# A change to a kernel

A Trainium2 kernel in raw Bass. Each change is traced through the code before it is run; then its result is given, and at the end why.

## The inputs

From the reference program:

~~~python
kernel_name = 'mk_xattn_seq_d4_seqx_r4_67b0c2'
~~~

The reference program's inputs, by name, type and shape:

~~~text
x: float32 [32, 128, 1024]
ctx_4096: float32 [32, 128, 1024]
mask_Bx1x4096_ff1: float32 [32, 1, 1024]
L0_xattn_W_in: float32 [384, 128]
L0_xattn_b_in: float32 [384]
L0_xattn_W_out: float32 [128, 128]
L0_xattn_b_out: float32 [128]
L1_xattn_W_in: float32 [384, 128]
L1_xattn_b_in: float32 [384]
L1_xattn_W_out: float32 [128, 128]
L1_xattn_b_out: float32 [128]
L2_xattn_W1: float32 [6, 6]
L2_xattn_g1: float32 [6]
L2_xattn_b1: float32 [6]
L2_xattn_W2: float32 [3, 6]
L2_xattn_g2: float32 [3]
L2_xattn_b2: float32 [3]
L2_xattn_W3: float32 [1, 3]
L2_xattn_g3: float32 [1]
L2_xattn_b3: float32 [1]
L3_xattn_W_in: float32 [384, 128]
L3_xattn_b_in: float32 [384]
L3_xattn_W_out: float32 [128, 128]
L3_xattn_b_out: float32 [128]
~~~

## The kernel

This version passes the check below. Parts that the changes do not touch are left out, as marked.

~~~python
import itertools
from contextlib import ExitStack
import numpy as np
import concourse.bass as bass
from concourse import mybir
F32 = mybir.dt.float32
BF16 = mybir.dt.bfloat16
U16 = mybir.dt.uint16
ALU = mybir.AluOpType
ACT = mybir.ActivationFunctionType
AX = mybir.AxisListType
N, C, T = 32, 128, 1024
H, DH, CHUNK = 8, 16, 64
NT = T // 128
K, KP = 30, 32
ROUNDS = KP // 8
EPS = 1e-5
TINY = 1e-20
NEG_BIG = -3.0e38
SIGN_SCALE, SIGN_TIE = 2.0 ** 80, 1e-30
LAYERS = 3
KEY_BUFS = 3
BPB = 2
# ... lines 24 to 26 left out
PAIRS = T // (2 * CHUNK)
BSTEPS = LAYERS * PAIRS
STEPS = BPB * BSTEPS
PASSES = BPB * LAYERS
TILES = BPB * NT
SPAN = STEPS // TILES
HALF = T // 2
# ... lines 34 to 40 left out
LINKS = 7
TABLE_LINKS, SELECT_LINKS, R2_LINKS = 4, 3, 3
LOW_AT, TABLE_AT, HIGH_AT, OWN_AT = 4, 5, 11, 12
# ... lines 44 to 54 stand in the diff
def real(i, r, per):
    return not isinstance(i, int) or 0 <= i * per + r < BODY * per
def uses_of_step(i, s):
    uses = []
    u, w = s // BSTEPS, s // PAIRS
    if real(i, s, STEPS):
        for h in XX_AT.get(s % BSTEPS, ()):
# ... lines 62 to 84 left out
def use_parity(i, use):
    name, rel, h = use
    at = (1 if not isinstance(i, int) else i) * (BPB if name == "xx" else PASSES) + rel
# ... lines 88 to 101 left out
START = 1
def start_counts(pool, counts):
    for count in counts:
        pool.sem_inc(count, START)
def attention_and_neighbours(nc, dram, keep):
    with ExitStack() as es:
        def sb(name, shape, dt=F32):
            return es.enter_context(nc.sbuf_tensor(name, shape, dt))
        def ps(name, shape, dt=F32):
            return es.enter_context(nc.psum_tensor(name, shape, dt))
        counts = []
        def sem(name):
            counts.append(es.enter_context(nc.semaphore(name)))
            return counts[-1]
# ... lines 116 to 119 left out
        neg3 = sb("neg3", [64, 1])
        half_neg = sb("half_neg", [128, 128])
# ... lines 122 to 125 left out
        pow_half = sb("pow_half", [128, 1])
        iota_p = sb("iota_p", [128, 1])
# ... lines 128 to 139 left out
        v_b = sb("v_b", [128, 2, 16, 128])
# ... lines 141 to 159 left out
        iota8 = sb("iota8", [128, 8], BF16)
        turns = sb("turns", [128, 2])
# ... lines 162 to 167 left out
        rel = sb("rel", [128, 3, NT, GROUPS])
        own = sb("own", [128, 3, NT, GROUPS])
# ... lines 170 to 176 stand in the diff
        signs = sb("signs", [128, 2, NF])
        angle = sb("angle", [128, 2, NF])
        hot, ratio, base = low_all, apart[:, 0:2, :], sqr[:, 0:2, :]
        across, turn, left_half = r2[:, 0, :], r2[:, 1, :], good[:, 0, :]
        PJ = ps("PJ", [128, 2, 512])
        PD = ps("PD", [128, 512])
        G = ps("G", [128, 512])
# ... lines 184 to 189 stand in the diff
        x_in = [sem(f"x_in{u}") for u in range(BPB)]
        mask_in = [sem(f"mask_in{u}") for u in range(BPB)]
# ... lines 192 to 211 left out
        o_ready = sem("o_ready")
# ... lines 213 to 242 left out
        r2_step = sem("r2_step")
        r2_ready = sem("r2_ready")
        good_ready = sem("good_ready")
        legs_ready = sem("legs_ready")
        sides_ready = sem("sides_ready")
# ... lines 248 to 253 left out
        ratio_ready = sem("ratio_ready")
        angle_ready = sem("angle_ready")
# ... lines 256 to 264 stand in the diff
        def landed(eng, arrivals, i, u):
            eng.wait_ge(arrivals[u % BPB], START + (i + u // BPB + 1) * 16)
# ... lines 267 to 280 left out
        def lagging(i, s, at):
            v, rest_of = divmod(s - BSTEPS - at, BSTEPS)
            return v if rest_of == 0 and real(i, v, BPB) else None
# ... lines 284 to 288 left out
        def alone(eng):
            eng.sem_inc(passed, 1)
        block = es.enter_context(nc.Block())
        @block.sync
        def _(sp):
# ... lines 294 to 350 left out
            def step(i, s):
# ... lines 352 to 386 left out
                if v is not None:
# ... lines 388 to 393 left out
                    if more(i, v):
                        sp.dma_start(mask[:, v % BPB, :], dram["mask"][b + BPB].broadcast_to([128, T])).then_inc(mask_in[v % BPB], 16)
# ... lines 396 to 398 left out
                v = lagging(i, s, OWN_AT)
                if v is not None:
                    b = i * BPB + v
                    sp.wait_ge(apart_ready, START + b)
                    alone(sp)
                    mine = dram["ctx"][b].rearrange("c (t q g) -> c q t g", q=4, g=GROUPS)
# ... lines 405 to 420 stand in the diff
            sp.wait_ge(y3_out, START + N * 16)
            sp.wait_ge(nbr_out, START + N * 16)
        @block.tensor
        def _(pe):
# ... lines 425 to 429 left out
            def squares(i, ub, h):
# ... lines 431 to 433 left out
                pe.matmul(bank, half_neg[:, :], sq[:, h * HALF:(h + 1) * HALF], start=True, stop=True).then_inc(pj_ready, 1)
            def projection(i, name, pw, h):
# ... lines 436 to 444 left out
                for m in range(8):
                    t0 = (8 * h + m) * CHUNK
                    for e in range(2):
                        last = pe.matmul(bank[64 * e:64 * e + 64, m * 64:(m + 1) * 64], ctx[:, pu % BPB, t0:t0 + CHUNK],
                                         w_v[:, e, :, :], start=True, stop=True)
                last.then_inc(pj_ready, 1)
            def fetch(i, v, t, e):
# ... lines 452 to 456 left out
                for g in range(GROUPS // 2):
                    col = (e * (GROUPS // 2) + g) * 128
                    for part in range(3):
                        last = pe.matmul(G[:, g * 24:(g + 1) * 24], hot[:, t % 2, col:col + 128], table[:, v % BPB, part, :],
                                         start=(part == 0), stop=(part == 2))
                last.then_inc(fetched, 1)
            def projected(i, r):
                h = (r % PAIRS) // 4
                bank = claim(i, ("y", r // PAIRS, h))
                pe.wait_ge(o_ready, START + i * STEPS + r + 1)
                pe.matmul(bank, w_out[:, (r // PAIRS) % LAYERS, :], o_t[:, (r // 4) % 2, :], start=True, stop=True).then_inc(pj_ready, 1)
            def step(i, s):
                u, w, p = s // BSTEPS, s // PAIRS, s % PAIRS
                if real(i, s, STEPS):
# ... lines 471 to 480 left out
                    for cols in (slice(0, 256), slice(256, 512)):
                        for ch in range(2):
                            here = slice(toks + ch * CHUNK, toks + (ch + 1) * CHUNK)
                            last = pe.matmul(bank[64 * ch:64 * ch + 64, cols], q_t[:, w % 2, here], k_bd[:, s // 2 % KEY_BUFS, s % 2 * 2 + ch, cols],
# ... lines 485 to 500 left out
                if real(i, r, STEPS):
                    pe.wait_ge(normed, START + i * STEPS + r + 1)
                    pe.wait_ge(pt_ready, START + i * STEPS + r)
                    for m in range(4):
                        last = pe.transpose(PT[:, m * 128:(m + 1) * 128], prob[:, r % 4, m * 128:(m + 1) * 128], ident[:, :])
                    last.then_inc(transposed, 1)
                r = s - LAG_PV
                if real(i, r, STEPS):
                    pe.wait_ge(pt_ready, START + i * STEPS + r + 1)
                    pe.wait_ge(o_ready, START + i * STEPS + r)
                    for ch in range(2):
                        for g in range(4):
                            last = pe.matmul(OP[32 * g:32 * g + 32, r % 2, ch * CHUNK:(ch + 1) * CHUNK],
                                             v_b[:, (r // PAIRS) % 2, 2 * (r % PAIRS) + ch, 32 * g:32 * g + 32],
                                             prob_t[:, r % 2, g * 128 + ch * CHUNK:g * 128 + (ch + 1) * CHUNK],
                                             start=True, stop=True)
                    last.then_inc(pv_ready, 1)
                r = s - LAG_O
                if real(i, r, STEPS) and r % 4 == 3:
                    projected(i, r)
                for e in range(2):
# ... lines 522 to 527 stand in the diff
                else:
                    projection(0, name, rel, h)
            all_steps(pe, step)
        @block.scalar
        def _(act):
            act.wait_ge(consts_in, START + 16 * NCONST)
            act.wait_ge(zeroed, START + 2)
            act.activation(k_bias[:, :], b_in[:, :, 1], ACT.Identity, scale=DH ** -0.5).then_inc(bias_ready, 1)
# ... lines 536 to 550 left out
            def projection(i, name, pw, h):
                done = at_least(i, START + i * STEPS + PAIRS * (pw - 1), START)
# ... lines 553 to 563 left out
                for e in range(2):
                    src = bank[64 * e:64 * e + 64, :].rearrange("p (m d) -> p m d", d=DH)
                    dst = v_b[64 * e:64 * e + 64, pw % 2, 8 * h:8 * h + 8, :].rearrange("p m (g e d) -> p (m g) e d", g=4, e=2)[:, :, e, :]
                    last = act.activation(dst, src, ACT.Identity)
# ... lines 568 to 574 left out
            def step(i, s):
# ... lines 576 to 604 left out
                if real(i, s, STEPS):
# ... lines 606 to 608 left out
                    for g in range(8):
                        last = act.activation(prob[:, s % 4, g * CHUNK:(g + 1) * CHUNK], SC[:, s % 2, g * CHUNK:(g + 1) * CHUNK], ACT.Exp,
# ... lines 611 to 625 left out
                if real(i, r, STEPS) and r % PAIRS == PAIRS - 1 and place(r)[0] < 2:
                    jj, uu = place(r)
                    act.wait_ge(rstd_ready, START + i * 2 * BPB + 2 * uu + jj + 1)
                    act.activation(xb[:, uu % BPB, :], y_b[:, y_half(r // PAIRS), :], ACT.Identity, scale=rstd[:, jj, 1:2], bias=rstd[:, jj, 2:3]).then_inc(applied[jj], 1)
                for e in range(2):
                    at = lagging_tile(i, s, FETCH_AT + e)
                    if at is not None:
# ... lines 633 to 635 left out
                        act.activation(picked[:, at[1] % 2, e * HALF_G:(e + 1) * HALF_G], G[:, 0:HALF_G], ACT.Identity).then_inc(picked_ready, 1)
# ... lines 637 to 640 left out
                at = lagging_tile(i, s, SELECT_AT)
                if at is not None and at[1] + 2 < NT:
                    load_low(i, at[0], at[1] + 2)
                v = lagging(i, s, SQUARE_REL_AT)
                if v is not None:
                    act.wait_ge(apart_ready, START + i * BPB + v + 1)
                    act.activation(sqr[:, :, :], apart[:, :, :], ACT.Square).then_inc(sqr_ready, 1)
                v = lagging(i, s, ROOT_AT)
# ... lines 649 to 661 stand in the diff
                    act.wait_ge(sign_step, START + b + 1)
                    act.activation(left_half, signs[:, 0, :], ACT.Identity, scale=-float(np.pi / 4), bias=turns[:, 1:2]).then_inc(signs_ready, 1)
# ... lines 664 to 670 stand in the diff
                if name == "xx":
                    squares(0, rel, h)
# ... lines 673 to 678 stand in the diff
            pool.memset(v_b[:, 0, :, :], 0.0).then_inc(zeroed, 1)
            pool.memset(v_b[:, 1, :, :], 0.0).then_inc(zeroed, 1)
            pool.memset(k_bd[:, :, :, :], 0.0).then_inc(zeroed, 1)
            pool.wait_ge(consts_in, START + 16 * NCONST)
            def split_row(i, ub, part, prior):
                row = dist_row[:, ub % BPB, :]
                if prior is None:
# ... lines 686 to 689 left out
                if part == 0:
# ... lines 691 to 695 left out
                    last = pool.tensor_copy(row[0:96, :], vrow[0:96, :])
                if part == 1:
                    last = pool.tensor_tensor(rest[0:96, :], vrow[0:96, :], row[0:96, :], ALU.subtract)
                if part == 2:
                    last = pool.tensor_copy(row[32:64, :], rest[32:64, :])
                if part == 3:
                    last = pool.tensor_copy(row[64:96, :], rest[64:96, :])
                if part == 4:
                    last = pool.tensor_tensor(rest[64:96, :], rest[64:96, :], row[64:96, :], ALU.subtract)
# ... lines 705 to 780 left out
            def select(i, v, t):
# ... lines 782 to 796 left out
                pool.tensor_tensor(rel[:, :, t, :].rearrange("p c g -> p g c"), view[:, :, 0, :], view[:, :, 1, :], ALU.add).then_inc(selected, 1)
            def features(i, s):
                v = lagging(i, s, APART_AT)
                if v is not None:
# ... lines 801 to 803 left out
                    pool.tensor_tensor(apart[:, :, :], rel[:, :, :, :].rearrange("p c t g -> p c (t g)"),
                                       own[:, :, :, :].rearrange("p c t g -> p c (t g)"), ALU.subtract).then_inc(apart_ready, 1)
                v = lagging(i, s, R2_AT)
                if v is not None:
                    b = i * BPB + v
                    pool.wait_ge(sqr_ready, START + b + 1)
# ... lines 810 to 819 stand in the diff
                if v is not None:
                    b = i * BPB + v
                    pool.wait_ge(good_ready, START + b + 1)
                    pool.wait_ge(r2_ready, START + b + 1)
                    alone(pool)
                    pool.tensor_tensor(across, apart[:, 0, :], good[:, 1, :], ALU.mult)
                    pool.tensor_tensor(legs[:, :, :], apart[:, 1:3, :], good[:, :, :], ALU.mult).then_inc(legs_ready, 1)
                v = lagging(i, s, TURN_AT)
                if v is not None:
                    b = i * BPB + v
                    pool.wait_ge(signs_ready, START + b + 1)
                    pool.tensor_tensor(turn, left_half, signs[:, 1, :], ALU.mult).then_inc(turn_ready, 1)
                v = lagging(i, s, RATIO_AT)
                if v is not None:
                    b = i * BPB + v
                    pool.wait_ge(inverse_ready, START + b + 1)
                    pool.tensor_tensor(ratio[:, :, :], legs[:, :, :], base[:, :, :], ALU.mult).then_inc(ratio_ready, 1)
                v = lagging(i, s, SPH_AT)
                if v is not None:
                    b = i * BPB + v
                    pool.wait_ge(angle_ready, START + b + 1)
                    pool.wait_ge(turn_ready, START + b + 1)
# ... lines 842 to 847 stand in the diff
        @block.vector
        def _(dve):
            dve.wait_ge(consts_in, START + 16 * NCONST)
            def mask_rows(i, ub):
                dve.wait_ge(by_chunk_in[ub % BPB], START + (i + ub // BPB + 1) * 32)
                dve.wait_ge(scored, at_least(i, START + i * STEPS + BSTEPS * (ub - 1), START))
                dve.tensor_scalar(mask_row[:, ub % BPB, :], by_chunk[:, :], 0.0, neg3[:, 0:1], ALU.is_le, ALU.mult).then_inc(mask_row_ready, 1)
            def neighbours(i, r):
# ... lines 856 to 862 left out
                def after(what):
                    for p, group in enumerate(TOP_PARTS):
                        if what in group.split():
                            dve.wait_ge(top_step, START + counted_before(p, group.split().index(what) + 1))
                            alone(dve)
                for at, op in enumerate(TOP_PARTS[part].split()):
# ... lines 869 to 887 left out
                    else:
# ... lines 889 to 891 left out
                        last = dve.max_index(nbr[:, uu % BPB, t, k * 8:(k + 1) * 8], best, row)
                        if op == "i3":
                            last.then_inc(topped, 1)
            def step(i, s):
# ... lines 896 to 931 left out
                at = lagging_tile(i, s, HOT_AT)
# ... lines 933 to 943 left out
            def indices(i, v):
                b = i * BPB + v
                n = 0
                def link(ins):
                    nonlocal n
                    n += 1
                    ins.then_inc(low_step, 1)
                    dve.wait_ge(low_step, START + b * 2 + n)
                    alone(dve)
# ... lines 953 to 960 left out
                dve.tensor_copy(high[:, :, :], high_u[:, :].unsqueeze(2).to_broadcast([128, NF, 2])).then_inc(high_pair, 1)
# ... lines 962 to 965 left out
ROWS, PIECES = 3 * N, 2 * K
LOADS = (0, 4, 12, 20, K)
PARTS_S = 4
SHARE = N * NT // PARTS_S
# ... lines 970 to 978 stand in the diff
        def ps(name, shape, dt=F32):
            return es.enter_context(nc.psum_tensor(name, shape, dt))
        def sem(name):
            return es.enter_context(nc.semaphore(name))
        S = sb("sph_rows", [128, 4, K, NF])
# ... lines 984 to 987 left out
        v1 = sb("v1", [128, 6, 3])
# ... lines 989 to 998 left out
        g1c = sb("g1c", [ROWS, 2])
        b1c = sb("b1c", [ROWS, 2])
        g2c = sb("g2c", [ROWS, 1])
        b2c = sb("b2c", [ROWS, 1])
        L1 = sb("L1", [ROWS, 2, 3, N])
# ... lines 1004 to 1010 stand in the diff
        mean = sb("mean", [128, 2])
        off = sb("off", [128, 2])
        var = sb("var", [128, 2])
        var_eps = sb("var_eps", [128, 2])
        inv = sb("inv", [128, 2])
        gain = [sb(f"gain{n}", [128, w]) for n, w in ((1, 2), (2, 1), (3, 1))]
        shift = [sb(f"shift{n}", [128, w]) for n, w in ((1, 2), (2, 1), (3, 1))]
        top = sb("top", [128, N * NT])
        total = sb("total", [128, N * NT])
        Z = ps("Z", [128, BANKS, 512])
        SUM = ps("SUM", [128, 512])
        par_in = sem("par_in")
        sph_in = [sem(f"sph_in{x}") for x in range(len(LOADS) - 1)]
        serial = sem("serial")
# ... lines 1025 to 1031 stand in the diff
        z2_ready = sem("z2_ready")
        z2_kept = sem("z2_kept")
        h2_ready = sem("h2_ready")
        z3_ready = sem("z3_ready")
        z3_kept = sem("z3_kept")
        z3_seen = sem("z3_seen")
# ... lines 1038 to 1043 left out
        def wait(eng, name):
            eng.wait_ge(serial, SERIAL.index(name) + 1)
        def mark(ins):
            ins.then_inc(serial, 1)
        at = dict(zip([name for name, _ in BN_ROW], itertools.accumulate([width for _, width in BN_ROW], initial=0)))
# ... lines 1049 to 1052 left out
        delta, blocks, chan = [tables[0:ROWS, edge[j]:edge[j + 1]] for j in range(3)]
        even = tables[:, edge[3]:edge[4]]
# ... lines 1055 to 1063 left out
        PAIRS_K = K // 2
        @block.sync
        def _(sp):
            sp.dma_start(row[:, :], dram["bn_row"].broadcast_to([128, row.shape[1]])).then_inc(par_in, 16)
            sp.dma_start(tables[:, :], dram["bn_tables"]).then_inc(par_in, 16)
            for x, (k0, k1) in enumerate(zip(LOADS, LOADS[1:])):
                for c in range(3):
                    src = dram["sph"][c].rearrange("n (q k) f -> n q k f", q=4)[:, :, k0:k1, :]
                    sp.dma_start(S[N * c:N * (c + 1), :, k0:k1, :], src).then_inc(sph_in[x], 16)
            sp.wait_ge(par_in, 16 * 2)
        @block.tensor
        def _(pe):
            pe.wait_ge(par_in, 16 * 2)
            wait(pe, "weights")
            def first_layer(x, half, bank):
                pe.matmul(Z[0:ROWS, bank, :], L1[:, half, :, :].rearrange("p j b -> p (j b)"), piece(x), start=True, stop=True).then_inc(z1_ready, 1)
            def across(n, rows, width):
                mean_of = blocks if rows == ROWS else even
                wait(pe, f"local{n}")
# ... lines 1083 to 1101 stand in the diff
                w = x - 2
                if w >= 0:
                    pe.wait_ge(h1_ready, w + 1)
                    if w >= 3:
                        pe.wait_ge(z2_kept, w - 2)
                    for half in range(2):
                        last = pe.matmul(Z[0:ROWS, 4 + w % 3, :], L2[:, half, :, :].rearrange("p o b -> p (o b)"), h1[:, w % 3, half, :],
                                         start=(half == 0), stop=(half == 1))
                    last.then_inc(z2_ready, 1)
            across(2, ROWS, 1)
            for m in range(PAIRS_K):
                pe.wait_ge(h2_ready, m + 1)
                if m < BANKS:
                    pe.wait_ge(z2_kept, PIECES)
                else:
                    pe.wait_ge(z3_kept, m - BANKS + 1)
                for q in range(4):
                    last = pe.matmul(Z[:, m % BANKS, :], L3[:, q, :, :].rearrange("p r b -> p (r b)"), pair(m)[:, q, :], start=(q == 0), stop=(q == 3))
                last.then_inc(z3_ready, 1)
            across(3, 128, 1)
        @block.gpsimd
        def _(pool):
            pool.memset(minus_half[:, :], -0.5).then_inc(plink, 1)
            pool.wait_ge(plink, 1)
            for n, (rows, width) in enumerate(((ROWS, 2), (ROWS, 1), (128, 1))):
                wait(pool, f"var{n + 1}")
                pool.tensor_scalar(var_eps[0:rows, 0:width], var[0:rows, 0:width], 1.0, EPS, ALU.mult, ALU.add).then_inc(plink, 1)
                pool.wait_ge(plink, n + 2)
                mark(pool.tensor_tensor(inv[0:rows, 0:width], var_eps[0:rows, 0:width], minus_half[0:rows, 0:width], ALU.pow))
        @block.scalar
        def _(act):
            wait(act, "gain1")
            for x in range(PIECES + 3):
                if x < PIECES:
# ... lines 1136 to 1142 stand in the diff
                if w >= 0:
                    act.wait_ge(z2_seen, w + 1)
                    act.activation(piece(w), Z[0:ROWS, 4 + w % 3, :], ACT.Identity).then_inc(z2_kept, 1)
            wait(act, "gain2")
            for m in range(PAIRS_K + 2):
                if m < PAIRS_K:
                    act.activation(pair(m), pair(m), ACT.Identity, scale=gain[1][0:ROWS, 0:1], bias=shift[1][0:ROWS, 0:1]).then_inc(u2_ready, 1)
                w = m - 2
                if w >= 0:
                    act.wait_ge(z3_ready, w + 1)
                    act.activation(kept(w), Z[:, w % BANKS, :], ACT.Identity).then_inc(z3_kept, 1)
            wait(act, "gain3")
            act.wait_ge(z3_turned, PAIRS_K)
# ... lines 1156 to 1166 left out
        def _(dve):
            n = 0
            def link(ins):
                nonlocal n
                n += 1
                ins.then_inc(dlink, 1)
                dve.wait_ge(dlink, n)
# ... lines 1174 to 1179 left out
            def own_block(dst, spread, src):
                wide = list(spread.shape)
                mine = chan
                for _ in range(len(wide) - 2):
                    mine = mine.unsqueeze(1)
                link(dve.tensor_tensor(spread, src, mine.to_broadcast(wide), ALU.mult))
                link(dve.tensor_reduce(dst, spread, AX.X, ALU.add))
# ... lines 1187 to 1193 left out
            wide = [ROWS, 6, N]
            dve.tensor_tensor(L1[:, :, :, :].rearrange("p h j b -> p (h j) b"), delta.unsqueeze(1).to_broadcast(wide),
                              v1c[:, :].unsqueeze(2).to_broadcast(wide), ALU.mult)
            wide = [ROWS, 3, N]
            for half in range(2):
                dve.tensor_tensor(L2[:, half, :, :], delta.unsqueeze(1).to_broadcast(wide),
                                  w2c[:, :, half].unsqueeze(2).to_broadcast(wide), ALU.mult)
# ... lines 1201 to 1211 stand in the diff
                mark(last)
                wait(dve, f"mean{which}")
                at = (slice(0, rows), slice(0, width))
                link(dve.tensor_copy(mean[at], SUM[0:rows, 0:width]))
                link(dve.tensor_tensor(off[at], mv[0:rows, 0:width, 0], mean[at], ALU.subtract))
                link(dve.tensor_tensor(off[at], off[at], off[at], ALU.mult))
# ... lines 1218 to 1228 stand in the diff
                    dve.wait_ge(z2_ready, w + 1)
                    dve.bn_stats(st2[:, 0, w, :], Z[0:ROWS, 4 + w % 3, :]).then_inc(z2_seen, 1)
                if x < PIECES:
                    dve.wait_ge(u1_ready, 2 * x + 2)
                    u1 = h1[:, x % 3, :, :].rearrange("p h c -> p (h c)")
                    dve.scalar_tensor_tensor(u1, u1, SLOPE, u1, ALU.mult, ALU.max).then_inc(h1_ready, 1)
            norm(2, st2, ROWS, 1, g2c[:, :], b2c[:, :])
            for m in range(PAIRS_K + 2):
                if m < PAIRS_K:
                    dve.wait_ge(u2_ready, m + 1)
                    dve.scalar_tensor_tensor(pair(m), pair(m), SLOPE, pair(m), ALU.mult, ALU.max).then_inc(h2_ready, 1)
                w = m - 2
                if w >= 0:
                    dve.wait_ge(z3_kept, w + 1)
                    dve.bn_stats(st3[:, 0, w, :], kept(w)).then_inc(z3_seen, 1)
# ... lines 1244 to 1259 left out
DM_BANKS = 4
QG = NT // 2 * GROUPS
def neighbour_sum(nc, dram, keep):
    with ExitStack() as es:
        def sb(name, shape, dt=F32):
            return es.enter_context(nc.sbuf_tensor(name, shape, dt))
        def ps(name, shape, dt=F32):
            return es.enter_context(nc.psum_tensor(name, shape, dt))
        counts = []
        def sem(name):
            counts.append(es.enter_context(nc.semaphore(name)))
            return counts[-1]
# ... lines 1272 to 1297 left out
        DM = ps("DM", [128, DM_BANKS, 512])
        XT = ps("XT", [128, 2, 512])
        AG = ps("AG", [128, 2, 512])
# ... lines 1301 to 1516 left out
        def _(dve):
# ... lines 1518 to 1520 left out
                def link(ins):
                    nonlocal n
                    n += 1
                    ins.then_inc(dstep, 1)
                    dve.wait_ge(dstep, START + b(D_STEPS, n))
# ... lines 1526 to 1561 left out
            def read_sum(b, u, hh):
                dve.wait_ge(summed, START + b(2, hh + 1))
                half = slice(hh * HALF, (hh + 1) * HALF)
# ... lines 1565 to 1603 left out
            moments_of(counter(BODY_D - 1, BPD - 1), BPD - 1)
D_STEPS = 3
# ... lines 1606 to 1611 stand in the diff
        neighbour_sum(nc, dram, keep)
def high_bits(a):
    return (np.asarray(a, np.float32).view(np.uint32) >> 16).astype(np.uint16)
def widened(bits):
    return (np.asarray(bits).astype(np.uint32) << 16).view(np.float32)
def constants():
    out = {"ident": np.eye(128, dtype=np.float32)}
# ... lines 1619 to 1625 left out
    left, parts = np.float32(-1e9), []
# ... lines 1627 to 1629 left out
    assert left == 0
    out["neg3"] = np.zeros((64, 1), np.float32)
# ... lines 1632 to 1637 stand in the diff
    tables = np.zeros((128, sum(BN_TABLES)), np.float32)
    rows = np.eye(3, dtype=np.float32)
    tables[0:ROWS] = np.concatenate([np.tile(np.eye(N, dtype=np.float32), (3, 1)), np.kron(rows, np.full((N, N), 1.0 / N, np.float32)),
                                     np.repeat(rows, N, axis=0), np.full((ROWS, 128), 1.0 / 128, np.float32)], axis=1)
# ... lines 1642 to 1647 left out
def kernel(**inputs):
# ... lines 1649 to 1651 left out
    arrays, dram = {}, {}
    def given(name, a):
        a = np.ascontiguousarray(a)
        arrays[f"in_{name}"] = a
        return nc.dram_tensor(f"in_{name}", a.shape, mybir.dt.from_np(a.dtype), kind="ExternalInput").ap()
# ... lines 1657 to 1665 left out
        dram[name] = given(name, a)
# ... lines 1667 to 1669 left out
    dram["nbr"] = nc.dram_tensor("nbr_scratch", (N, 128, NT * KP), U16, kind="Internal").ap()
    dram["low"] = nc.dram_tensor("low_scratch", (N, NT, GROUPS * 128), BF16, kind="Internal").ap()
    dram["sph"] = [nc.dram_tensor(f"sph_scratch{c}", (N, 128, NF), F32, kind="Internal").ap() for c in range(3)]
    dram["x2"] = nc.dram_tensor("x2_scratch", (N, C, T), F32, kind="Internal").ap()
# ... lines 1674 to 1678 left out
~~~

## The check

Each version is built for the chip and then run in the instruction-level simulator with its race detector on. The run must end, and the outputs must be finite and agree with the reference within bounds. A version can fail by a data race, a semaphore race, a deadlock, NaN or inf, wrong values, a read of memory that it has not written, or a refusal by the build. The simulator fills memory that was never written with NaN and refuses most reads of bytes that still belong to an earlier tile.

## Change 1, to the kernel above

~~~diff
--- before.py
+++ after.py
@@ -44,11 +44,15 @@
 LOW_OUT_AT, LOW_IN_AT = 5, 6
 HOT_AT, FETCH_AT, SELECT_AT = 8, 10, 12
 APART_AT, SQUARE_REL_AT, R2_AT, ROOT_AT, LEGS_AT, ACROSS_AT, BASE_AT, INVERSE_AT = 34, 35, 36, 38, 39, 41, 42, 43
-RATIO_AT, ANGLE_AT, TURN_AT, SPH_AT, SPH_OUT_AT = 44, 44, 45, 46, 47
-TAIL = SPH_OUT_AT + 1
+RATIO_AT, ANGLE_AT, TURN_AT, SPH_AT, SPH_OUT_AT = 44, 44, 44, 45, 46
+RHO_OUT_AT, TYPICAL_AT, CENTRE_AT, GRAM_AT = 39, 42, 46, 47
+TAIL = GRAM_AT + 1
 GROUPS = 32
 NF = NT * GROUPS
 HALF_G = GROUPS // 2 * 24
+STRIPS, STRIP = NF // 32, 32
+GRAM = 3 * STRIP
+TYPICAL = KP // 2
 TOP_PARTS = ("M0 m2 I0 i2", "R0 r2 M1 m3", "I1 i3 R1")
 DIST_BUFS = 4
 assert DH * H == 128
@@ -170,7 +174,10 @@
         apart = sb("apart", [128, 3, NF])
         sqr = sb("sqr", [128, 3, NF])
         r2 = sb("r2", [128, 2, NF])
-        r2m = sb("r2m", [128, 3, NF])
+        centred = sb("centred", [128, STRIPS, GRAM + 1])
+        r2m = centred[:, :, :].rearrange("p j x -> p (j x)")[:, 0:3 * NF].rearrange("p (c f) -> p c f", c=3)
+        real_rows = sb("real_rows", [128, 1])
+        typical, gram = keep["typical"], keep["gram"]
         sides = sb("sides", [128, 4, NF])
         good = sb("good", [128, 2, NF])
         legs = sb("legs", [128, 2, NF])
@@ -184,6 +191,7 @@
         SC = ps("SC", [128, 2, 512])
         PT = ps("PT", [128, 512])
         OP = ps("OP", [128, 2, 128])
+        GR = ps("GR", [128, 128])
         consts_in = sem("consts_in")
         zeroed = sem("zeroed")
         ctx_in = [sem(f"ctx_in{u}") for u in range(BPB)]
@@ -256,9 +264,14 @@
         flip_step = sem("flip_step")
         sph_ready = sem("sph_ready")
         sph_out = sem("sph_out")
+        rho_out = sem("rho_out")
+        typical_in = sem("typical_in")
+        centre_ready = sem("centre_ready")
+        gram_ready = sem("gram_ready")
+        gram_kept = sem("gram_kept")
         passed = sem("passed")
         CONSTS = [(ident, dram["ident"]), (pick3, dram["pick3"]), (two_chunks, dram["two_chunks"]),
-                  (neg3, dram["neg3"]), (half_neg, dram["half_neg"]), (pow_half, dram["pow_half"]), (iota_p, dram["iota_p"]), (iota8, dram["iota8"]), (turns, dram["turns"])]
+                  (neg3, dram["neg3"]), (half_neg, dram["half_neg"]), (pow_half, dram["pow_half"]), (iota_p, dram["iota_p"]), (iota8, dram["iota8"]), (turns, dram["turns"]), (real_rows, dram["real_rows"])]
         NCONST = len(CONSTS) + 4 * LAYERS
         def copied(eng, i, use):
             eng.wait_ge(pj_free[use_parity(i, use)], START + use_count(i, use, 2))
@@ -405,16 +418,30 @@
                     for c, row in enumerate((0, 2, 1)):
                         for q in range(4):
                             sp.dma_start(own[32 * q:32 * q + 32, c, :, :], mine[row, q:q + 1].broadcast_to([32, NT, GROUPS])).then_inc(own_in, 16)
+                v = lagging(i, s, RHO_OUT_AT)
+                if v is not None:
+                    b = i * BPB + v
+                    sp.wait_ge(sides_ready, START + b + 1)
+                    alone(sp)
+                    sp.dma_start(dram["sph"][0][b], sides[:, 0, :]).then_inc(rho_out, 16)
+                v = lagging(i, s, TYPICAL_AT)
+                if v is not None:
+                    b = i * BPB + v
+                    sp.wait_ge(rho_out, START + 16)
+                    alone(sp)
+                    sp.wait_ge(centre_ready, START + b)
+                    alone(sp)
+                    sp.dma_start(typical[:, :], dram["sph"][0][0, TYPICAL:TYPICAL + 1, 0:1].broadcast_to([128, 1])).then_inc(typical_in, 16)
                 v = lagging(i, s, SPH_OUT_AT)
                 if v is not None:
                     b = i * BPB + v
                     sp.wait_ge(sph_ready, START + b + 1)
                     alone(sp)
-                    sp.dma_start(dram["sph"][0][b], sides[:, 0, :]).then_inc(sph_out, 16)
                     for c in range(2):
                         sp.dma_start(dram["sph"][1 + c][b], angle[:, c, :]).then_inc(sph_out, 16)
             all_steps(sp, step)
-            sp.wait_ge(sph_out, START + N * 48)
+            sp.wait_ge(sph_out, START + N * 32)
+            sp.wait_ge(rho_out, START + N * 16)
             alone(sp)
             for u in range(BPB):
                 sp.wait_ge(x2_out[u], START + BODY * 16)
@@ -522,6 +549,13 @@
                     at = lagging_tile(i, s, FETCH_AT + e)
                     if at is not None:
                         fetch(i, at[0], at[1], e)
+                v = lagging(i, s, GRAM_AT)
+                if v is not None:
+                    pe.wait_ge(centre_ready, START + i * BPB + v + 1)
+                    for j in range(STRIPS):
+                        last = pe.matmul(GR[0:GRAM, 0:GRAM + 1], centred[:, j, 0:GRAM], centred[:, j, :], start=False, stop=True, skip_group_check=True)
+                    last.then_inc(gram_ready, 1)
+            pe.matmul(GR[0:GRAM, 0:GRAM + 1], v_b[:, 0, 0, 0:GRAM], v_b[:, 0, 0, 0:GRAM + 1], start=True, stop=True)
             for name, rel, h in FIRST_USES:
                 if name == "xx":
                     squares(0, rel, h)
@@ -649,13 +683,13 @@
                 if v is not None:
                     b = i * BPB + v
                     act.wait_ge(r2_ready, START + b + 1)
-                    act.wait_ge(sph_out, START + b * 48)
-                    act.activation(sides[:, 0:3, :], r2m[:, :, :], ACT.Sqrt).then_inc(sides_ready, 1)
+                    act.wait_ge(rho_out, START + b * 16)
+                    act.wait_ge(centre_ready, START + b)
+                    act.activation(sides[:, 0:3, :], r2m, ACT.Sqrt).then_inc(sides_ready, 1)
                 v = lagging(i, s, ACROSS_AT)
                 if v is not None:
                     b = i * BPB + v
                     act.wait_ge(legs_ready, START + b + 1)
-                    act.wait_ge(sph_out, START + b * 48)
                     act.activation(sides[:, 3, :], across, ACT.Abs).then_inc(across_ready, 1)
                     act.activation(signs[:, 0, :], across, ACT.Sign, scale=SIGN_SCALE, bias=turns[:, 0:1]).then_inc(sign_step, 1)
                     act.activation(signs[:, 1, :], legs[:, 1, :], ACT.Sign, scale=SIGN_SCALE, bias=turns[:, 0:1])
@@ -664,7 +698,7 @@
                 v = lagging(i, s, ANGLE_AT)
                 if v is not None:
                     act.wait_ge(ratio_ready, START + i * BPB + v + 1)
-                    act.wait_ge(sph_out, START + (i * BPB + v) * 48)
+                    act.wait_ge(sph_out, START + (i * BPB + v) * 32)
                     act.activation(angle[:, :, :], ratio[:, :, :], ACT.Arctan).then_inc(angle_ready, 1)
             square(0, 0, True)
             for name, rel, h in FIRST_USES:
@@ -673,6 +707,9 @@
                 else:
                     projection(0, name, rel, h)
             all_steps(act, step)
+            act.wait_ge(gram_ready, START + N)
+            act.activation(gram[0:GRAM, :], GR[0:GRAM, 0:GRAM + 1], ACT.Identity).then_inc(gram_kept, 1)
+            act.wait_ge(gram_kept, START + 1)
         @block.gpsimd
         def _(pool):
             start_counts(pool, counts)
@@ -810,10 +847,12 @@
                     pool.tensor_tensor(r2[:, 1, :], sqr[:, 0, :], sqr[:, 2, :], ALU.add).then_inc(r2_step, 1)
                     pool.wait_ge(r2_step, START + b * R2_LINKS + 1)
                     pool.tensor_tensor(r2[:, 0, :], r2[:, 1, :], sqr[:, 1, :], ALU.add).then_inc(r2_step, 1)
+                    pool.wait_ge(gram_ready, START + b)
+                    alone(pool)
                     pool.wait_ge(r2_step, START + b * R2_LINKS + 2)
                     alone(pool)
-                    pool.tensor_scalar(r2m[:, 0:3:2, :], r2[:, :, :], TINY, 1.0, ALU.max, ALU.mult).then_inc(r2_step, 1)
-                    pool.tensor_scalar(good[:, :, :], r2[:, :, :], TINY, 1.0, ALU.is_ge, ALU.mult).then_inc(good_ready, 1)
+                    pool.tensor_scalar(r2m[:, 0:3:2, :], r2[:, :, :], TINY, None, ALU.max).then_inc(r2_step, 1)
+                    pool.tensor_scalar(good[:, :, :], r2[:, :, :], TINY, None, ALU.is_ge).then_inc(good_ready, 1)
                     pool.wait_ge(r2_step, START + b * R2_LINKS + 3)
                     pool.tensor_tensor(r2m[:, 1, :], r2m[:, 2, :], sqr[:, 1, :], ALU.add).then_inc(r2_ready, 1)
                 v = lagging(i, s, LEGS_AT)
@@ -842,6 +881,20 @@
                     pool.tensor_tensor(angle[:, 1, :], angle[:, 1, :], signs[:, 0, :], ALU.mult).then_inc(flip_step, 1)
                     pool.wait_ge(flip_step, START + b + 1)
                     pool.tensor_tensor(angle[:, 1, :], angle[:, 1, :], turn, ALU.add).then_inc(sph_ready, 1)
+                v = lagging(i, s, CENTRE_AT)
+                if v is not None:
+                    b = i * BPB + v
+                    pool.wait_ge(sides_ready, START + b + 1)
+                    alone(pool)
+                    pool.wait_ge(typical_in, START + (b + 1) * 16)
+                    alone(pool)
+                    pool.wait_ge(sph_ready, START + b + 1)
+                    alone(pool)
+                    pool.tensor_copy(centred[:, :, GRAM:GRAM + 1], real_rows[:, :].unsqueeze(1).to_broadcast([128, STRIPS, 1]))
+                    pool.tensor_scalar(centred[:, :, 0:STRIP], sides[:, 0, :].rearrange("p (j f) -> p j f", f=STRIP), typical[:, 0:1], real_rows[:, 0:1], ALU.subtract, ALU.mult)
+                    for c in range(2):
+                        last = pool.tensor_scalar(centred[:, :, (c + 1) * STRIP:(c + 2) * STRIP], angle[:, c, :].rearrange("p (j f) -> p j f", f=STRIP), real_rows[:, 0:1], 0.0, ALU.mult, ALU.add)
+                    last.then_inc(centre_ready, 1)
             for part in range(SPLITS + 1):
                 split_row(0, 0, part, None)
             all_steps(pool, step)
@@ -970,9 +1023,11 @@
 BN_ROW = (("W1", 36), ("W2", 18), ("W3", 3), ("g1", 6), ("g2", 3), ("g3", 1), ("b1", 6), ("b2", 3), ("b3", 1))
 BN_TABLES = (N, ROWS, 3, 128)
 BANKS = 7
-SERIAL = ["weights"] + [f"{what}{n}" for n in (1, 2, 3) for what in ("local", "mean", "spread", "var_sum", "var", "inv", "gain")]
+SERIAL = ["weights", "second_moments", "pooled", "var1", "inv1", "gain1"]
+SERIAL += [f"{what}{n}" for n in (2, 3) for what in ("local", "mean", "spread", "var_sum", "var", "inv", "gain")]
+POINTS = N * T * K
 def batch_norms(nc, dram, keep):
-    att = keep["att"]
+    att, gram, typical = keep["att"], keep["gram"], keep["typical"]
     with ExitStack() as es:
         def sb(name, shape, dt=F32):
             return es.enter_context(nc.sbuf_tensor(name, shape, dt))
@@ -1004,7 +1059,16 @@
         L2 = sb("L2", [ROWS, 2, 3, N])
         L3 = sb("L3", [ROWS, 4, 4, N])
         h1 = sb("h1", [ROWS, 3, 2, 512])
-        st1 = sb("st1", [ROWS, 2, PIECES, 6])
+        w1r = sb("w1r", [ROWS, 2, 3])
+        w1p = sb("w1p", [ROWS, 2, 3, 3])
+        pairs = sb("pairs", [ROWS, 3, N])
+        second = sb("second", [ROWS, 4])
+        own_second = sb("own_second", [ROWS, 3, 4])
+        pooled = sb("pooled", [ROWS, 3, 4])
+        centre = sb("centre", [ROWS, 3])
+        cov = sb("cov", [ROWS, 3, 3])
+        spread = sb("spread", [ROWS, 2, 3, 3])
+        along = sb("along", [ROWS, 2, 3])
         st2 = sb("st2", [ROWS, 1, PIECES, 6])
         st3 = sb("st3", [128, 1, K // 2, 6])
         mv = sb("mv", [128, 2, 2])
@@ -1025,7 +1089,6 @@
         dlink = sem("c_dlink")
         plink = sem("c_plink")
         z1_ready = sem("z1_ready")
-        z1_read = sem("z1_read")
         u1_ready = sem("u1_ready")
         h1_ready = sem("h1_ready")
         z2_seen = sem("z2_seen")
@@ -1083,19 +1146,13 @@
                 mark(pe.matmul(SUM[0:rows, 0:width], mean_of, mv[0:rows, 0:width, 0], start=True, stop=True))
                 wait(pe, f"spread{n}")
                 mark(pe.matmul(SUM[0:rows, 2:2 + width], mean_of, off[0:rows, 0:width], start=True, stop=True))
-            for y in range(2 * PIECES):
-                x, half = y // 2, y % 2
-                if half == 0 and x % 4 == 0 and x // 2 in LOADS:
-                    pe.wait_ge(sph_in[LOADS.index(x // 2)], 3 * 16)
-                if y >= BANKS:
-                    pe.wait_ge(z1_read, y - BANKS + 1)
-                first_layer(x, half, y % BANKS)
-            across(1, ROWS, 2)
+            wait(pe, "second_moments")
+            mark(pe.matmul(SUM[0:ROWS, 0:12], even[0:ROWS, 0:ROWS], own_second[:, :, :].rearrange("p c x -> p (c x)"), start=True, stop=True))
             for x in range(PIECES + 2):
                 if x < PIECES:
-                    if x < 2:
-                        pe.wait_ge(z1_read, 2 * PIECES)
-                    else:
+                    if x % 4 == 0 and x // 2 in LOADS:
+                        pe.wait_ge(sph_in[LOADS.index(x // 2)], 3 * 16)
+                    if x >= 2:
                         pe.wait_ge(u1_ready, 2 * (x - 1))
                     for half in range(2):
                         first_layer(x, half, 2 * (x % 2) + half)
@@ -1136,7 +1193,7 @@
                     if x >= 3:
                         act.wait_ge(z2_ready, x - 2)
                     for half in range(2):
-                        act.wait_ge(z1_ready, 2 * PIECES + 2 * x + half + 1)
+                        act.wait_ge(z1_ready, 2 * x + half + 1)
                         act.activation(h1[:, x % 3, half, :], Z[0:ROWS, 2 * (x % 2) + half, :], ACT.Identity, scale=gain[0][0:ROWS, half:half + 1],
                                        bias=shift[0][0:ROWS, half:half + 1]).then_inc(u1_ready, 1)
                 w = x - 3
@@ -1201,11 +1258,29 @@
             for q in range(4):
                 last = dve.tensor_scalar(L3[:, q, q, :], delta, w3c[:, 0:1], None, ALU.mult)
             mark(last)
-            for y in range(2 * PIECES):
-                dve.wait_ge(z1_ready, y + 1)
-                dve.bn_stats(st1[:, y % 2, y // 2, :], Z[0:ROWS, y % BANKS, :]).then_inc(z1_read, 1)
+            own_block(w1r[:, :, :], w1p[:, :, :, :], v1[0:ROWS, :, :].rearrange("p (h j) c -> p h c j", h=2))
+            link(dve.tensor_tensor(pairs[:, :, :], gram[0:ROWS, 0:ROWS].rearrange("p (c f) -> p c f", c=3),
+                                   delta.unsqueeze(1).to_broadcast([ROWS, 3, N]), ALU.mult))
+            dve.tensor_reduce(second[:, 0:3], pairs[:, :, :], AX.X, ALU.add)
+            link(dve.tensor_copy(second[:, 3:4], gram[0:ROWS, ROWS:ROWS + 1]))
+            mark(dve.tensor_tensor(own_second[:, :, :], second[:, :].unsqueeze(1).to_broadcast([ROWS, 3, 4]),
+                                   chan.unsqueeze(2).to_broadcast([ROWS, 3, 4]), ALU.mult))
+            wait(dve, "pooled")
+            link(dve.tensor_scalar(pooled[:, :, :].rearrange("p c x -> p (c x)"), SUM[0:ROWS, 0:12], 128.0 / POINTS, None, ALU.mult))
+            link(dve.tensor_copy(centre[:, :], pooled[:, :, 3]))
+            link(dve.tensor_tensor(cov[:, :, :], centre[:, :].unsqueeze(2).to_broadcast([ROWS, 3, 3]), centre[:, :].unsqueeze(1).to_broadcast([ROWS, 3, 3]), ALU.mult))
+            link(dve.tensor_tensor(cov[:, :, :], pooled[:, :, 0:3], cov[:, :, :], ALU.subtract))
+            for half in range(2):
+                last = dve.tensor_tensor(spread[:, half, :, :], cov[:, :, :], w1r[:, half, :].unsqueeze(1).to_broadcast([ROWS, 3, 3]), ALU.mult)
+            link(last)
+            link(dve.tensor_reduce(along[:, :, :], spread[:, :, :, :], AX.X, ALU.add))
+            link(dve.tensor_tensor(along[:, :, :], along[:, :, :], w1r[:, :, :], ALU.mult))
+            mark(dve.tensor_reduce(var[0:ROWS, :], along[:, :, :], AX.X, ALU.add))
+            link(dve.tensor_tensor(centre[:, 0:1], centre[:, 0:1], typical[0:ROWS, :], ALU.add))
+            link(dve.tensor_tensor(along[:, :, :], w1r[:, :, :], centre[:, :].unsqueeze(1).to_broadcast([ROWS, 2, 3]), ALU.mult))
+            link(dve.tensor_reduce(mean[0:ROWS, :], along[:, :, :], AX.X, ALU.add))
             def norm(which, st, rows, width, g, b):
-                done, count = {1: (z1_read, 2 * PIECES), 2: (z2_seen, PIECES), 3: (z3_seen, PAIRS_K)}[which]
+                done, count = {2: (z2_seen, PIECES), 3: (z3_seen, PAIRS_K)}[which]
                 dve.wait_ge(done, count)
                 for w in range(width):
                     last = dve.bn_aggr(mv[0:rows, w, :], st[:, w, :, :].rearrange("p x s -> p (x s)"))
@@ -1218,11 +1293,13 @@
                 mark(dve.tensor_tensor(off[at], off[at], mv[0:rows, 0:width, 1], ALU.add))
                 wait(dve, f"var_sum{which}")
                 mark(dve.tensor_copy(var[at], SUM[0:rows, 2:2 + width]))
+                scale_and_shift(which, at, g, b)
+            def scale_and_shift(which, at, g, b):
                 wait(dve, f"inv{which}")
                 link(dve.tensor_tensor(gain[which - 1][at], inv[at], g, ALU.mult))
                 link(dve.tensor_tensor(shift[which - 1][at], mean[at], gain[which - 1][at], ALU.mult))
                 mark(dve.tensor_tensor(shift[which - 1][at], b, shift[which - 1][at], ALU.subtract))
-            norm(1, st1, ROWS, 2, g1c[:, :], b1c[:, :])
+            scale_and_shift(1, (slice(0, ROWS), slice(0, 2)), g1c[:, :], b1c[:, :])
             for x in range(PIECES + 3):
                 w = x - 3
                 if w >= 0:
@@ -1606,6 +1683,8 @@
 def build(nc, dram):
     with ExitStack() as es:
         keep = {}
+        keep["gram"] = es.enter_context(nc.sbuf_tensor("gram", [128, GRAM + 1], F32))
+        keep["typical"] = es.enter_context(nc.sbuf_tensor("typical", [128, 1], F32))
         attention_and_neighbours(nc, dram, keep)
         keep["att"] = es.enter_context(nc.sbuf_tensor("att_all", [128, N * NT, KP], F32))
         batch_norms(nc, dram, keep)
@@ -1632,6 +1711,7 @@
     out["neg3"][[0, 1, 2, 32, 33, 34], 0] = parts * 2
     out["half_neg"] = np.full((128, 128), -0.5, np.float32)
     out["pow_half"] = np.full((128, 1), -0.5, np.float32)
+    out["real_rows"] = (np.arange(128) % KP < K).astype(np.float32).reshape(128, 1)
     out["turns"] = np.tile(np.array([SIGN_TIE, np.pi / 4], np.float32), (128, 1))
     out["iota8"] = high_bits(np.tile(np.arange(8, dtype=np.float32)[None, :], (128, 1)))
     out["iota_p"] = np.arange(128, dtype=np.float32).reshape(128, 1)
~~~

### Trace

1. Hunks in order.
 - Constants: TURN, SPH and SPH_OUT move one step earlier. RHO_OUT 39, TYPICAL 42, CENTRE 46 and GRAM 47 appear, and TAIL = 48.
 - Buffers: `centred` [128,8,97], with `r2m` as a view of it; `real_rows`; kept `typical` and `gram`.
 - PSUM: `GR` [128,128].
 - Semaphores: rho_out, typical_in, centre_ready, gram_ready, gram_kept. One more constant is loaded.
 - Sync: rho goes out early, `typical` is read back, sph_out counts 32 per batch.
 - PE: eight accumulating matmuls per batch, and one zeroing matmul before FIRST_USES.
 - ACT: waits on rho_out and centre_ready, and a final copy of GR.
 - Pool: wait on gram_ready, scalar forms with None, and the centring block.
 - batch_norms: the first statistics pass and z1_read go, replaced by moments from `gram`. SERIAL, the z1_ready counts and the sph_in waits change.
 - build and constants: the two kept tensors and `real_rows`.

2. Shapes. NF = 8*32 = 256, STRIPS = 8 and GRAM = 96. `centred` holds 8*97 = 776 elements and the view takes 768, so it fits. The matmul has K = 128, M = 96, N = 97, and writes 388 bytes per partition of GR. This is legal.

3. Does TAIL reach the last gram? BSTEPS = 24 and STEPS = 48. In the tail, s = 47 gives 47-24-47 = -24, so v = -1, the last batch. It is reached.

4. Alias r2m/centred. Pool writes r2m for batch b after `pool.wait_ge(gram_ready, START + b)`, so PE has read the previous centred. ACT reads r2m, then increments sides_ready, and the centring block waits `sides_ready, START + b + 1`. The alias is ordered both ways.

5. sides and angle. ACT rewrites sides[0:3] after `rho_out, START + b * 16` and `centre_ready, START + b`, which covers the DMA and pool's read. For angle, the next ACT write waits ratio_ready of the next batch, a pool instruction issued after the centring. That ratio itself waits inverse_ready of its own batch, the next one. The outgoing DMA is covered by `sph_out, START + (...) * 32`. No fault appears here.

6. typical. For b = 0 sync waits rho_out 17. The DMA for b = 1 cannot be issued until ACT's b = 1 root, which waits rho_out 17, so only batch 0 meets that count. Rewriting waits centre_ready START+b, after pool's last read. The value is always sph[0][0,15,0]. Good.

7. Is the zeroing matmul's operand ready? It reads `v_b[:, 0, 0, 0:GRAM + 1]`, written by `pool.memset(v_b[:, 0, :, :], 0.0).then_inc(zeroed, 1)`. The hunk adds no wait on zeroed in PE. ACT waits `zeroed, START + 2`, but PE's opening lines 425 to 429 are left out. `claim` has to be defined for PE somewhere and may fill most of them. A wait on consts_in would not order the memset. This stays open as a possible race. ACT's later write to v_b follows a pj_ready from a matmul issued after this one, and matmuls finish in order, so that side is ordered.

8. Where does GR lie? PSUM has 16 KiB per partition. PJ takes 4096, PD 2048, G 2048, SC 4096, PT 2048 and OP 2*128*4 = 1024, a sum of 15360 bytes. GR adds 512, which gives 15872 of 16384. It fits only when packed behind OP: the first seven banks are whole, and bank 7 holds OP at 0..1023 and GR at 1024..1535. If tensors took whole banks, nine would be needed and the build would refuse. Either way GR gets no bank of its own.

9. Who else touches bank 7? Each step, PE writes OP with `start=True` on partitions 32g..32g+31 for g = 0..3, and increments pv_ready. Another engine then reads OP and increments o_ready. PE guards the next write with `pe.wait_ge(o_ready, START + i * STEPS + r)`, so the PV write never meets the previous OP read although OP has two slots. Gram waits only centre_ready.
 At the first gram, tail position s = 23 of the next body, PE issues PV for r = s - LAG_PV with pv_ready, then any projection or fetch, then eight matmuls into GR. The `projected` wait concerns r = s - LAG_O, and only every fourth r; the lag constants are left out. No printed wait covers the o_ready of the PV just issued, and that read starts on pv_ready. A PE write to GR and an ACT or DVE read of OP then share bank and quadrant. The Trainium skill's page "PSUM — Partial Sum Buffer" calls this a collision even at disjoint columns. Nothing printed orders them.

10. What of the written bits? The same page says a start matmul clears the bits of the whole 2 KiB bank on the quadrants it writes. OP's start=True matmuls cover all four quadrants every step. Between gram b and gram b+1 lie 24 steps of them, up to gram 29; only a few lie before gram 30 and none between grams 30 and 31, which both fall in the tail. Up to gram 30, the first strip of b+1 has `start=False` with clear bits, so it overwrites what GR held; strips 1 to 7 then add. GR would end as the moments of batches 30 and 31 only, while `128.0 / POINTS` divides by all 32 batches. The variance would be about 16 times too small and gain1 far too large. The initial zero matmul does not help, since its bits are gone after the first PV. Wrong values follow if the run gets that far.

11. ACT's end: `gram_ready, START + N` then a copy from GR. That wait covers PE's writes into GR, so it is ordered.

12. batch_norms. The serial order is weights 1, second_moments 2, pooled 3, var1 4, inv1 5, gain1 6, each marked once: dve, dve, pe, dve, pool, dve. ACT's z1_ready is 2x+half+1, from first_layer alone. Z banks 0..3 are guarded by u1_ready 2(x-1), and sph_in waits stand at x = 0, 8, 24, 40. The even table is 1/128, undone by the factor 128. `second[:, 0:3]` is reduced before a linked copy on the same in-order engine. `mean` and `var` are filled before scale_and_shift. The algebra gives w^T cov w and w·(centre+typical) as required.

13. Pool scalar forms with None as the second operand compute the same max and is_ge. The centring operands are SBUF only. real_rows is covered by NCONST through CONSTS.

14. Weighing. The buffers outside PSUM are well ordered. The faults centre on GR in OP's bank: an unordered PE write against the OP reader, met from the first gram, and the cleared bits, which ruin the sum by the second batch and would show only in the final comparison. The possible v_b race is earlier still and of the same kind. The race is expected to be reported first, with wrong values the close alternative.

Verdict before the run: it fails with a data race (chance of passing: 14 in 100).

### Result

The version was refused by the build.

~~~text
AssertionError: ran out of PSUM while allocating tensor GR (dt.float32[128, 128])
  line 1756, in kernel: build(nc, dram)
  line 1688, in build: attention_and_neighbours(nc, dram, keep)
  line 194, in attention_and_neighbours: GR = ps("GR", [128, 128])
  line 115, in ps: return es.enter_context(nc.psum_tensor(name, shape, dt))
~~~

## Trying a fix

Step 8's second case holds: the message refuses `GR`, `dt.float32[128, 128]`, because the eight banks are taken. Steps 9 and 10 rule out squeezing it into OP's bank. A repair can use borrowed columns, ordered against their bank's reader, and keep the running sum outside PSUM.

~~~diff
--- before.py
+++ after.py
@@ -192,5 +192,5 @@
         PT = ps("PT", [128, 512])
         OP = ps("OP", [128, 2, 128])
-        GR = ps("GR", [128, 128])
+        GR = G[0:GRAM, HALF_G:HALF_G + GRAM + 1]
         consts_in = sem("consts_in")
         zeroed = sem("zeroed")
@@ -552,9 +552,14 @@
                 v = lagging(i, s, GRAM_AT)
                 if v is not None:
-                    pe.wait_ge(centre_ready, START + i * BPB + v + 1)
+                    b = i * BPB + v
+                    at = lagging_tile(i, s, FETCH_AT + 1)
+                    pe.wait_ge(picked_ready, START + (b + 1) * (2 * NT) + (0 if at is None else 2 * at[1] + 2))
+                    pe.wait_ge(gram_kept, START + b + 1)
+                    pe.wait_ge(centre_ready, START + b + 1)
+                    pe.matmul(GR, ident[0:GRAM, 0:GRAM], gram[0:GRAM, :], start=True, stop=False)
                     for j in range(STRIPS):
-                        last = pe.matmul(GR[0:GRAM, 0:GRAM + 1], centred[:, j, 0:GRAM], centred[:, j, :], start=False, stop=True, skip_group_check=True)
+                        last = pe.matmul(GR, centred[:, j, 0:GRAM], centred[:, j, :], start=False, stop=(j == STRIPS - 1))
                     last.then_inc(gram_ready, 1)
-            pe.matmul(GR[0:GRAM, 0:GRAM + 1], v_b[:, 0, 0, 0:GRAM], v_b[:, 0, 0, 0:GRAM + 1], start=True, stop=True)
+                    pe.wait_ge(gram_kept, START + b + 2)
             for name, rel, h in FIRST_USES:
                 if name == "xx":
@@ -701,4 +706,8 @@
                     act.wait_ge(sph_out, START + (i * BPB + v) * 32)
                     act.activation(angle[:, :, :], ratio[:, :, :], ACT.Arctan).then_inc(angle_ready, 1)
+                v = lagging(i, s, GRAM_AT)
+                if v is not None:
+                    act.wait_ge(gram_ready, START + i * BPB + v + 1)
+                    act.activation(gram[0:GRAM, :], GR, ACT.Identity).then_inc(gram_kept, 1)
             square(0, 0, True)
             for name, rel, h in FIRST_USES:
@@ -708,7 +717,5 @@
                     projection(0, name, rel, h)
             all_steps(act, step)
-            act.wait_ge(gram_ready, START + N)
-            act.activation(gram[0:GRAM, :], GR[0:GRAM, 0:GRAM + 1], ACT.Identity).then_inc(gram_kept, 1)
-            act.wait_ge(gram_kept, START + 1)
+            act.wait_ge(gram_kept, START + N + 1)
         @block.gpsimd
         def _(pool):
@@ -717,4 +724,5 @@
             pool.memset(v_b[:, 1, :, :], 0.0).then_inc(zeroed, 1)
             pool.memset(k_bd[:, :, :, :], 0.0).then_inc(zeroed, 1)
+            pool.memset(gram[:, :], 0.0).then_inc(gram_kept, 1)
             pool.wait_ge(consts_in, START + 16 * NCONST)
             def split_row(i, ub, part, prior):
~~~

Fetches fill G's columns 0 to 383, so 384 to 480 hold the product. Each batch starts with an identity matmul of the saved sum, adds eight strips, and ACT stores it before PE goes on; cleared bits no longer matter. The `picked_ready` count likely matches the left-out tile schedule, with a fetch in the same step. A wrong count could race, and PE's new waits could deadlock. Faults in the moments may still be hidden. Chance of passing: 66 in 100.

The patched version passed the check.

The run confirms that the patched version builds and agrees with the reference; it was not run on a chip. The patch cures the refusal but gives up summing across batches in PSUM. PE's last `gram_kept` wait comes sooner than the next fetch into `G` needs. "Steps 9 and 10 rule out" is too strong: OP's bank might serve, ordered by `o_ready` and reseeded per batch. The `picked_ready` count is a guess at left-out lines; no run tested it alone.

## Why change 1 failed

The deciding rule comes from the message read with the code's shapes: the allocator does not pack a new tensor behind `OP` inside one bank, so a PSUM tensor costs whole 2 KiB banks here. The exact rounding rule is inferred, since the message gives GR's shape but neither the space left nor the rounding. Before the change the tensors used PJ 2, PD 1, G 1, SC 2, PT 1 and OP 1, exactly the banks there are.

The trace in hindsight. Step 8 went wrong. It summed bytes, wrote "It fits only when packed behind OP", named the refusal as the other branch, and never chose between them. Packing was then assumed, without a check, by steps 9, 10 and 14, and so the verdict of a data race was wrong: the build stops before anything can race. With the Trainium skill describing each bank as a separate 2 KiB RAM, the refusal was the branch to settle first. Step 6 also misread one index: `TYPICAL = KP // 2` with `KP` at 32 is 16, so the value read back is `sph[0][0,16,0]`, not `sph[0][0,15,0]`. This slip plays no part in the refusal.

Step 9's collision could not be met, since no program exists. In the patched version the product lies in G's bank instead, between the `picked_ready` and `gram_kept` waits.

Step 10's reading of the cleared bits follows the skill page. It would apply to G's bank too, where each fetch uses `start=(part == 0)`; the patched version escapes it because every batch begins with a `start=True` matmul of the saved sum. The v_b question of step 7 is not settled by the refused version or the patched one: the refusal came first, and the patched version drops the matmul that read `v_b` for GR.

To carry over. When a change adds a PSUM tensor in raw Bass, count whole 2 KiB banks for each tensor open at the same time against 8 before adding bytes. If the tensor is then folded into another's bank, check the order against that bank's readers and the start flags of its other matmuls.
